# A change to a kernel

A Trainium2 kernel in raw Bass. Each change is traced through the code before it is run; then its result is given, and at the end why.

## The inputs

From the reference program:

~~~python
kernel_name = 'mk_xattn_ffn_d1_seqx_r2_d04bd8'
~~~

The reference program's inputs, by name, type and shape:

~~~text
x: float32 [4, 2048, 512]
ctx_768: float32 [4, 77, 384]
L0_xattn_Wq: float32 [512, 512]
L0_xattn_bq: float32 [512]
L0_xattn_Wk: float32 [384, 512]
L0_xattn_bk: float32 [512]
L0_xattn_Wv: float32 [384, 512]
L0_xattn_bv: float32 [512]
L0_xattn_Wo: float32 [512, 512]
L0_xattn_bo: float32 [512]
L0_ffn_expert_embeddings: float32 [8, 512]
L0_ffn_first_linear: float32 [8, 1024, 512]
L0_ffn_second_linear: float32 [8, 512, 1024]
~~~

## The kernel

This version passes the check below. Parts that the changes do not touch are left out, as marked.

~~~python
from contextlib import ExitStack
import numpy as np
import concourse.bass as bass
from concourse import mybir
F32 = mybir.dt.float32
F16 = mybir.dt.float16
BF16 = mybir.dt.bfloat16
I32 = mybir.dt.int32
U32 = mybir.dt.uint32
ALU = mybir.AluOpType
ACT = mybir.ActivationFunctionType
AX_X = mybir.AxisListType.X
RMAX = bass.bass_isa.ReduceOp.max
P = 128
SLAB = 212832
B, SEQ, D = 4, 2048, 512
N = B * SEQ
T = N // P
TG = 2
NG = T // TG
GW = TG * P
# ... lines 22 to 26 left out
E, I, CAP = 8, 1024, 1024
EPS = 1e-5
CLAMP = 10000.0
DH = 32
PSC = 1024.0
XT = 3
RT = 5
SDB = 3
XO = 5
XR = 528
XB = [2, 6, 4, 4, 8, 8, 8, 8, 8, 8]
RG = [16, 16, 16, 12, 4]
RMAXN = 16
TAIL = 55
# ... lines 41 to 51 stand in the diff
    def __init__(self, sem):
        self.sem, self.n = sem, 0
    def up(self, ins):
# ... lines 55 to 60 left out
def alternate(*gens):
    gens = list(gens)
    while gens:
        for gen in list(gens):
            try:
# ... lines 66 to 72 stand in the diff
        base = nc.sbuf_base - SLAB
        place = [base]
        def size_of(shape, dt):
            return (int(np.prod(shape[1:])) * (2 if dt in (F16, BF16) else 4) + 31) // 32 * 32
        def sb(name, shape, dt):
            t = nc.alloc_sbuf_tensor_at(name, shape, dt, offset=place[0])
            place[0] += size_of(shape, dt)
            assert place[0] <= base + SLAB, (name, place[0] - base)
            return t
        identf = sb("identf", [P, P], F32)
# ... lines 83 to 87 left out
        embs = sb("embs", [P, 4, E], F32)
        embc = sb("embc", [P, 4, E], F32)
        embm = sb("embm", [P, E], F32)
# ... lines 91 to 96 left out
        scr = sb("scr", [P, 64], F32)
        lim = sb("lim", [P, 8], F32)
        idx = sb("idx", [P, 64], I32)
        acc = sb("acc", [P, 64], F32)
# ... lines 101 to 107 left out
        w1s = [sb("w1s0", [P, 2, 4, I], F16), None]
        early1 = place[0]
# ... lines 110 to 122 left out
        xnT = sb("xnT", [P, 2, 8, GW], F16)
# ... lines 124 to 126 left out
        ph = sb("ph", [P, 2, 2, NCH * P], F16)
        pT = sb("pT", [P, 2, 2, NCH, GW], F16)
        pt_end = place[0]
        partq = sb("partq", [P, 2, GW], F32)
        parto = sb("parto", [P, 2, 2 * GW], F32)
# ... lines 132 to 139 stand in the diff
        mv2 = sb("mv2", [P, T, 2], F32)
        rs1, nm1 = mv1[:, :, 1], mv1[:, :, 0]
        nw = sb("nw", [P, 2, RMAXN], F32)
        nw2 = sb("nw2", [P, 3, RMAXN], F32)
# ... lines 144 to 161 stand in the diff
        hcf = sb("hcf", [P, RMAXN, 2], F32)
# ... lines 163 to 182 stand in the diff
        wvf = sb("wvf", [P, 3, D], F32)
        orow = sb("orow", [1, P], F32)
        bvrow = sb("bvrow", [1, D], F32)
# ... lines 186 to 189 left out
        place[0] = early1
# ... lines 191 to 193 left out
        place[0] = early2
        stage2 = sb("stage2", [P, 4096], F32)
        assert place[0] == region
        w1s[1] = sb("w1s1", [P, 2, 4, I], F16)
        w2s = [sb(f"w2s{i}", [P, 2, 8, D], F16) for i in range(2)]
# ... lines 199 to 203 left out
        ps = ctx.enter_context(nc.psum_tensor("ps", [P, 8, 512], F32))
        banks = [ps[:, i, :] for i in range(8)]
        bT, bM = banks[0], banks[7]
# ... lines 207 to 212 left out
        S = {n: ctx.enter_context(nc.semaphore(n))
             for n in " ".join((LOADS, FROM_PE, FROM_ACT, FROM_DVE, FROM_POOL)).split() + rings}
        x_t = x.rearrange("(t p) d -> t p d", p=P)
        o_t = out.rearrange("(t p) d -> t p d", p=P)
        xr_t = xrow.rearrange("(t p) d -> t p d", p=P)
        flat3 = lambda a: a.rearrange("p a b -> p (a b)")
# ... lines 219 to 224 stand in the diff
        pieces = [piece for piece in pieces if piece[3] < piece[4]]
        VB = 16 * len(pieces)
        x_batch = [(sum(XB[:b]), sum(XB[:b + 1])) for b in range(len(XB))]
        r_span = [(sum(RG[:r]), sum(RG[:r + 1])) for r in range(len(RG))]
        span_of = [r for r, n in enumerate(RG) for _ in range(n)]
        in_dve = [n <= 8 for n in RG]
# ... lines 231 to 263 left out
        def f1_count(e, n, part=None):
            return n + 1 if part == 0 else 16 * e + n + 9
        rows = lambda table, e, s: bass.IndirectOffsetOnAxis(table[:, 8 * e + s:8 * e + s + 1].bitcast(U32), 0)
        def w_parts(e, m, k):
            dst = (w1s if m == 1 else w2s)[e % 2]
            return [dst[:, a].rearrange("p c n -> p (c n)")[:, k * 1024:(k + 1) * 1024] for a in range(2)]
        def attention_done(eng):
# ... lines 271 to 280 stand in the diff
            eng.wait_ge(S["pT1"], 16 * NG)
            eng.wait_ge(S["pv"], 2 * NG)
            eng.wait_ge(S["l2a"], T)
            for i in range(XO):
                eng.wait_ge(S[f"st{i}"], 32 * ((T - 1 - i) // XO + 1))
        def sync(sp):
# ... lines 287 to 309 left out
            def store_s(R):
                t0, t1 = r_span[R]
# ... lines 312 to 323 left out
            def values_place(b, k):
                if not (0 <= b < B and 0 <= k < len(pieces)):
                    return
                n, c, h, lo, hi = pieces[k]
# ... lines 328 to 344 left out
            def x_T(e, s):
                z = s % 4
                sp.wait_ge(S["xlo"], 8 * e + s + 1)
                if s == 0:
                    sp.wait_ge(S["f1"], f1_count(e - 1, 15))
                sp.dma_start_transpose(xT[:, :, s * P:(s + 1) * P], xh[:, z, :]).then_inc(S[f"xT{z}"], 16)
            sp.dma_start(ctxs[:, :, :], ctxT.rearrange("(c p) n -> p c n", p=P)).then_inc(S["l_k"], 16)
            sp.dma_start(wkf[:, :, :], wk.rearrange("(c p) n -> p c n", p=P)).then_inc(S["l_k"], 16)
            sp.dma_start(bks[:, :], bk).then_inc(S["l_k"], 16)
            sp.dma_start(bqs[:, :], bq).then_inc(S["l_k"], 16)
# ... lines 355 to 360 stand in the diff
            sp.dma_start(bvrow[:, :], bv).then_inc(S["l_v"], 16)
            load_r(4)
# ... lines 363 to 375 stand in the diff
                    load_x(h + 14)
                if h >= 1:
# ... lines 378 to 411 left out
        def gpsimd(pool):
            chain = Count(S["chain"])
            def norm_pool(b):
                t0, t1 = x_batch[b]
# ... lines 416 to 424 left out
            def newton(v, y, h, o, times, done=None):
                for _ in range(times):
# ... lines 427 to 437 left out
                    ins = pool.tensor_tensor(o, h, y, ALU.mult)
# ... lines 439 to 487 left out
            def all_max(n, order):
                pool.wait_ge(S["amax"], order)
                pool.partition_all_reduce(scr[:, 10 + n:11 + n], scr[:, n:n + 1], P, RMAX).then_inc(S["allmax"], 1)
# ... lines 491 to 513 left out
            pool.memset(warm[:, :], 0.0).then_inc(S["made"], 1)
            pool.wait_ge(S["made"], 1)
            pool.partition_all_reduce(warm[:, 1:2], warm[:, 0:1], P, RMAX).then_inc(S["made"], 1)
            pool.memset(identf[:, :], 0.0)
            pool.memset(onesh[:, :], 1.0).then_inc(S["made"], 1)
            pool.wait_ge(S["made"], 3)
            pool.affine_select(out=identf[:, :], in_=identf[:, :], compare_op=ALU.not_equal, fill=1.0, base=0,
                               pattern=[[-1, P]], channel_multiplier=1).then_inc(S["made"], 1)
# ... lines 522 to 527 stand in the diff
            pool.memset(stt[:, :, :, :].rearrange("p a b c -> p (a b c)"), 0.0).then_inc(S["made"], 1)
            for b in range(B):
                pool.memset(vb[:, b].rearrange("p a c k -> p (a c k)").bitcast(F32), 0.0).then_inc(S["vz"], 1)
            pool.wait_ge(S["zero"], 1)
            all_max(0, 1)
# ... lines 533 to 538 stand in the diff
            second = iter(())
            for h in range(-7, T):
# ... lines 541 to 549 stand in the diff
                    if h == seed_at(b) + 1:
                        first = norm_pool(b)
# ... lines 552 to 589 left out
        def scalar(act):
# ... lines 591 to 597 left out
            def keys_place(j):
                src = ksh[32 * j:32 * j + 32, 0, :].rearrange("p (g b k) -> p g b k", g=4, b=B)
# ... lines 600 to 602 left out
            def ln1_apply(t):
# ... lines 604 to 616 left out
                src = xr[:, t, :] if t < RT else xt[:, t % XT, :]
                act.activation(xnf[:, t % 2, :], src, ACT.Identity, scale=rs1[:, t:t + 1],
                               bias=nm1[:, t:t + 1]).then_inc(S["n1"], 1)
            def tx_hi(t):
                if not 0 <= t < T:
                    return
# ... lines 623 to 628 stand in the diff
            def q_hi(G, g):
                if not 0 <= G < NG:
                    return
                n = 4 * G + g
                src = bA[q_bank(G, g)][:, 0:GW]
                if n == 0:
                    act.wait_ge(S["fact"], 1)
# ... lines 636 to 666 left out
            def o_hi(G, half):
# ... lines 668 to 670 left out
                if n == 0:
                    act.wait_ge(S["lo"], 4)
                if G >= 2 and half == 0:
                    act.wait_ge(S["o"], TG * (G - 1))
                act.wait_ge(S["pv"], n + 1)
                src = bA[1 if 2 * G + half >= TAIL + 2 else 0][:, :]
                act.copy(o_both(G, 0, half), src)
# ... lines 678 to 690 stand in the diff
                act.activation(ex[:, 0:n], dd[:, 0:n], ACT.Exp).then_inc(S["ex"], 1)
            def onehot(G):
                t0 = TG * G
                R = span_of[t0]
                j0 = t0 - r_span[R][0]
                act.wait_ge(S["sx"], R + 1)
                if G >= 4:
# ... lines 698 to 704 stand in the diff
                    for k in range(2):
                        ins = act.activation(pick[:, G % 4, j, k, :], iota[:, :], ACT.Abs, scale=-1.0,
                                             bias=row[:, k:k + 1])
                    ins.then_inc(S["bend"], 1)
                    yield
                    wide = pick[:, G % 4, j].rearrange("p k n -> p (k n)")
                    act.wait_ge(S["bend"], TG * act_ones.index(G) + j + 1)
# ... lines 712 to 714 left out
            def w_hi(e, m, k):
# ... lines 716 to 721 left out
                act.activation(w_parts(e, m, k)[0], st[:, k * 1024:(k + 1) * 1024], ACT.Copy,
                               scale=scr[:, 40 + n:41 + n]).then_inc(S[f"w{m}hi"], 1)
# ... lines 724 to 738 left out
            def h_hi(e, n, part=None):
                half, ic = divmod(n, 8)
# ... lines 741 to 776 left out
            for h in range(-7, TAIL):
                G, half = divmod(h, 2)
                Q, part = divmod(h + 9, 2)
# ... lines 780 to 787 left out
                steps(ones, 1)
# ... lines 789 to 803 stand in the diff
            for h in range(TAIL, T):
                G, half = divmod(h, 2)
# ... lines 806 to 808 left out
                o_hi(G + 1, half)
# ... lines 810 to 816 stand in the diff
                    if H in act_ones:
                        steps(onehot(H), 4)
                if h == 62:
                    act.wait_ge(S["lo"], 3)
# ... lines 821 to 860 left out
        def tensor(pe):
            free = {"T": None, "A0": None, "A1": None, "M": None}
# ... lines 863 to 884 left out
            def tx(t):
                if not 0 <= t < T:
                    return
                if free["T"]:
                    pe.wait_ge(*free["T"])
                pe.wait_ge(S["n1"], t + 1)
                for k in range(4):
# ... lines 892 to 907 stand in the diff
                if G == 0 and g == 0:
                    pe.wait_ge(S["lo"], 1)
                if g == 0:
                    pe.wait_ge(S["xTl"], TG * G + TG)
                n = q_bank(G, g)
                if free[f"A{n}"]:
                    pe.wait_ge(*free[f"A{n}"])
                for k in range(4):
                    for i, (a, b) in enumerate(PASSES):
                        ins = pe.matmul(bA[n][:, 0:GW], wqh[:, b, k, g * P:(g + 1) * P], xnT[:, G % 2, 4 * a + k, :],
                                        start=(k == 0 and i == 0), stop=(k == 3 and i == 2))
                ins.then_inc(S["q"], 1)
                free[f"A{n}"] = S["qf"], 4 * G + g + 1
            def s_mm(t):
# ... lines 922 to 932 left out
                for g in range(4):
                    if n == 0:
                        pe.wait_ge(S["qlo"], 4 * G + g + 1)
                    for i, (a, c) in enumerate(((0, 0), (0, 1), (1, 0))):
                        for j in range(4):
                            strip = slice(DH * j, DH * (j + 1))
                            ins = pe.matmul(bS[j][:, NKV * g:NKV * (g + 1)], qT[strip, G % 2, a, g, tokens],
                                            kbv(b, c)[strip, g, j, :], start=(i == 0), stop=(i == 2),
                                            tile_position=(DH * j, 0))
# ... lines 942 to 969 left out
            def o_mm(t):
# ... lines 971 to 976 left out
                if free["A0"]:
                    pe.wait_ge(*free["A0"])
                pe.matmul(bA[0][:, :], onesb[:, :], bo3[:, :], start=True, stop=False)
                for g in range(4):
                    if j == 0 and g % 2 == 0:
                        pe.wait_ge(S["olo"], 2 * G + g // 2 + 1)
                    for i, (a, b) in enumerate(((0, 0), (0, 1), (1, 0))):
                        ins = pe.matmul(bA[0][:, :], oT[:, G % 2, a, g, j * P:(j + 1) * P], woh[:, b, g, :],
# ... lines 985 to 1007 stand in the diff
                pe.wait_ge(S["mask"], R + 1)
                if R:
                    pe.wait_ge(S["pm"], R)
                if free["M"]:
                    pe.wait_ge(*free["M"])
# ... lines 1013 to 1040 left out
            def turn_first(s):
                z = (s + 1) % 4
                if s == 0:
                    pe.wait_ge(S["x1"], T)
                if s >= 4:
                    pe.wait_ge(S["xlo"], s - 3)
                elif z == 0:
                    pe.wait_ge(S["cl"], T)
# ... lines 1049 to 1054 stand in the diff
                ins.then_inc(S["gT"], 1)
            def ffn1(e, n, part=None):
                half, ic = divmod(n, 8)
                f = f1_count(e, n, part)
                first, count = (4 * half, 4) if part is None else (4 * half + 2 * part, 2)
# ... lines 1060 to 1095 left out
            pe.wait_ge(S["made"], 5)
            pe.matmul(bM[:, 0:P], onesh[:, :], trih[:, :], start=True, stop=True)
            pe.matmul(bM[:, P:P + TPB], trih[:, :], onesh[:, 0:TPB], start=True, stop=True).then_inc(S["early"], 1)
            pe.wait_ge(S["made"], 4)
            tx(0)
# ... lines 1101 to 1146 stand in the diff
                    pe.transpose(bS[0][0:1, 0:P], scr[:, 4:5], identf[:, :]).then_inc(S["w1p"], 1)
                if h == 61:
                    pe.wait_ge(S["w1y"], 1)
                    pe.matmul(bS[0][:, 0:1], xs[0:1, 0, 0:P], scr[0:1, 14:15], start=True,
# ... lines 1151 to 1157 stand in the diff
            turn_first(0)
            turn_first(1)
# ... lines 1160 to 1171 left out
        def vector(dve):
            v = Count(S["v"])
            def then(ins):
                return v.up(ins)
            def ln1_stats(t):
                if not 0 <= t < T:
                    return
                if t < RT:
                    src = xr[:, t, :]
                    dve.wait_ge(S[f"l_r{t}"], 16)
                elif t < RT + XT:
                    src = xt[:, t % XT, :]
                    dve.wait_ge(S[f"l_x{t % XT}"], 16)
                else:
                    src = xs[:, t % 2, :]
# ... lines 1187 to 1201 left out
            def norm1(b):
                t0, t1 = x_batch[b]
# ... lines 1204 to 1225 left out
            def scale_of(n, k, order, least=2.0 ** -100):
                r, m = scr[:, 10 + n:11 + n], scr[:, 20 + n:21 + n]
                dve.wait_ge(S["allmax"], order)
                then(dve.tensor_scalar(m.bitcast(I32), r.bitcast(I32), 0x7F800000, None, ALU.bitwise_and))
                yield
                dve.wait_ge(S["v"], v.n)
                then(dve.tensor_scalar(m, m, least, None, ALU.max))
                yield
                dve.wait_ge(S["v"], v.n)
                then(dve.tensor_scalar(scr[:, 50 + n:51 + n], m, 2.0 ** -k, None, ALU.mult))
                yield
                dve.wait_ge(S["v"], v.n)
                dve.reciprocal(scr[:, 40 + n:41 + n], scr[:, 50 + n:51 + n]).then_inc(S["scale"], 1)
                yield
            def abs_max(n, ap):
                return dve.tensor_reduce(scr[:, n:n + 1], ap, AX_X, ALU.max, apply_absolute_value=True)
# ... lines 1242 to 1262 left out
            def keys_place(a, j):
                src = ksh[32 * j:32 * j + 32, a, :].rearrange("p (g b k) -> p g b k", g=4, b=B)
# ... lines 1265 to 1278 left out
                dve.tensor_scalar(lim[:, 4:5], lim[:, 0:1], -1.0, None, ALU.mult).then_inc(S["fact"], 1)
# ... lines 1280 to 1318 left out
                dve.tensor_reduce(sm[:, t % 2, hs], heads(t)[:, hs, :], AX_X, ALU.add).then_inc(S["sm"], 1)
            def s_recip(t):
# ... lines 1321 to 1324 left out
                dve.wait_ge(S["sm"], 2 * t + 2)
                dve.reciprocal(rr[:, t % 2, :], sm[:, t % 2, :]).then_inc(S["r"], 1)
            def residual(t):
                if not 0 <= t < T:
                    return
                slot = t % XO
                if t == 0:
# ... lines 1332 to 1338 stand in the diff
                dve.scalar_tensor_tensor(x1[:, slot, :], bA[0][:, :], co, xr[:, t % RT, :], ALU.mult,
                                         ALU.add).then_inc(S["x1"], 1)
            def ln2_stats(t):
                if not 0 <= t < T:
                    return
                dve.wait_ge(S["x1"], t + 1)
                dve.bn_stats(st6b[:, t % 4, :], x1[:, t % XO, :]).then_inc(S["l2s"], 1)
# ... lines 1346 to 1350 left out
            def second_norms(R):
                t0, t1 = r_span[R]
                n = t1 - t0
                vv, y, h, o = nw2[:, 0, 0:n], nw2[:, 1, 0:n], nw2[:, 2, 0:n], stt[:, R % 2, 0:n, 0]
                if R >= 2:
                    dve.wait_ge(S[f"st_s{R % 2}"], 16 * (R // 2))
                if R == 0:
                    dve.wait_ge(S["made"], 5)
                dve.wait_ge(S["l2a"], t1)
                then(dve.tensor_scalar(vv, mv2[:, t0:t1, 1], EPS, None, ALU.add))
                yield
                dve.wait_ge(S["v"], v.n)
                then(dve.tensor_scalar(y.bitcast(I32), vv.bitcast(I32), 1, None, ALU.arith_shift_right))
                yield
                dve.wait_ge(S["v"], v.n)
                ins = dve.tensor_scalar(y.bitcast(I32), y.bitcast(I32), -1.0, float(0x5F3759DF), ALU.mult, ALU.add)
                if in_dve[R]:
                    then(ins)
                    yield
                    yield from newton(vv, y, h, o)
# ... lines 1371 to 1389 stand in the diff
                        yield
                dve.wait_ge(S["v"], k)
                for j in range(n):
                    k = then(dve.max_index(ix[:, j, :], m8[:, j, :], lg[:, j, :]))
                    if j % 4 == 3:
                        yield
                k = then(dve.tensor_tensor(dd[:, 0:n], m8[:, 0:n, 1], m8[:, 0:n, 0], ALU.subtract))
                yield
# ... lines 1398 to 1404 stand in the diff
                k = then(dve.tensor_copy(ef[:, 0:n, :], ix[:, 0:n, 0:2]))
                yield
                dve.wait_ge(S["v"], k)
                k = then(dve.tensor_tensor(
                    oh[:, 0:n, :, :].rearrange("p j k e -> p (j k) e"),
# ... lines 1410 to 1446 left out
            def ranking(R):
                n = RG[R]
                pos = bM[:, 128:128 + n * E].rearrange("p (j e) -> p j e", j=n)
# ... lines 1450 to 1453 left out
                dve.tensor_tensor(pm[:, 0:n, 1, :], oh[:, 0:n, 1, :], pos, ALU.mult).then_inc(S["pm"], 1)
# ... lines 1455 to 1500 left out
                dve.tensor_tensor(acc[:, :], bM[:, 256:320], acc[:, :], ALU.add).then_inc(S["acc"], len(groups))
# ... lines 1502 to 1506 left out
                    dve.tensor_tensor(acc[:, :], acc[:, :], top[:, :], ALU.add).then_inc(S["up"], 1)
# ... lines 1508 to 1513 left out
                dve.tensor_scalar(gix[:, :], idx[:, :], float(N - 1), None, ALU.min).then_inc(S["idx"], 1)
# ... lines 1515 to 1549 left out
            def w_lo(e, m, k):
                n = w_scale(e, m)
                st = stage1 if m == 1 else stage2
                hi, lo = w_parts(e, m, k)
# ... lines 1554 to 1572 left out
            def gate_scale(e):
                n1, n2 = w_scale(e, 1), w_scale(e, 2)
# ... lines 1575 to 1579 left out
            def h_lo(e, n, part=None):
                half, ic = divmod(n, 8)
# ... lines 1582 to 1607 left out
            alternate(scale_of(0, 4, 1))
            dve.wait_ge(S["scale"], 1)
            dve.tensor_scalar(bqt[:, :], bqs[:, :], sq, None, ALU.mult).then_inc(S["fact"], 1)
# ... lines 1611 to 1616 stand in the diff
                                     ALU.subtract).then_inc(S["lo"], 1)
            tx_lo(0)
            dve.wait_ge(S["hi"], 2)
            dve.scalar_tensor_tensor(ksh[:, 1, :], flat3(kf[:, :, :]), sk, ksh[:, 0, :], ALU.mult,
                                     ALU.subtract).then_inc(S["lo"], 1)
# ... lines 1622 to 1625 left out
            dve.wait_ge(S["lo"], 2)
            for j in range(4):
                keys_place(1, j)
            alternate(factors())
# ... lines 1630 to 1636 stand in the diff
            route = iter(())
            weights = iter(())
            for h in range(-7, TAIL):
# ... lines 1640 to 1645 left out
                if h in (22, 38, 54):
                    route = ranking((h - 22) // 16)
# ... lines 1648 to 1653 stand in the diff
                steps(route, 1)
                s_recip(h + 5)
# ... lines 1656 to 1658 left out
                steps(route, 1)
                ln2_aggr(h)
# ... lines 1661 to 1685 stand in the diff
                                             ALU.subtract).then_inc(S["lo"], 1)
                if h in (19, 21, 23, 35, 37, 39, 51, 53, 55):
                    steps(route, 99)
                score(h + 7)
                if h == -7:
                    dve.wait_ge(S["kvf"], 8)
# ... lines 1692 to 1695 left out
            for h in range(TAIL, T):
# ... lines 1697 to 1702 left out
                    steps(ranking(3), 99)
                s_sum(h + 5, 0)
# ... lines 1705 to 1710 stand in the diff
                if h == 60:
# ... lines 1712 to 1804 left out
def build(nc, arrays):
    aps = {}
    for name, a in arrays.items():
# ... lines 1808 to 1814 stand in the diff
    c = np.ascontiguousarray
    return {
        "x": c(g["x"].reshape(N, D)),
        "ctxT": c(g["ctx_768"].transpose(2, 0, 1).reshape(CK, B * NKV)),
        "wq": c(g["L0_xattn_Wq"]),
        "bq": c(g["L0_xattn_bq"].reshape(4, P).T),
        "wk": c(g["L0_xattn_Wk"]),
        "bk": c(g["L0_xattn_bk"].reshape(4, P).T),
        "wv": c(g["L0_xattn_Wv"]),
# ... lines 1824 to 1829 stand in the diff
    }
def kernel(**inputs):
    import concourse.bacc as bacc
    from concourse.bass_utils import run_bass_kernel_spmd
# ... lines 1834 to 1838 left out
~~~

## The check

Each version is built for the chip and then run in the instruction-level simulator with its race detector on. The run must end, and the outputs must be finite and agree with the reference within bounds. A version can fail by a data race, a semaphore race, a deadlock, NaN or inf, wrong values, a read of memory that it has not written, or a refusal by the build. The simulator fills memory that was never written with NaN and refuses most reads of bytes that still belong to an earlier tile. The race detector takes semaphore waits and drains, with what follows from them, as order. Queue order serves between TensorE's matmuls and transposes, except in the row-tile case below; on another engine it does not order a compute instruction's write after an earlier compute instruction's read, whatever the distance. It also counts as data races, when nothing orders them, two engines on one PSUM bank and 32-partition quadrant, reads included; two matmuls from different row tiles of one tiling mode into one bank and quadrant; and two Pool instructions in which different Q7 cores both read or both write the same 16 partitions, the cores being counted from each operand's start partition. A wait on an engine's compute instruction covers its earlier compute instructions. Most reads of SBUF or PSUM bytes last written under another tensor's name are refused, padding included.

## Change 1, to the kernel above

~~~diff
--- before.py
+++ after.py
@@ -41,11 +41,11 @@
 LAST = 24
 PAIRS = [(g, c) for g in range(4) for c in range(GK * g // P, (GK * (g + 1) - 1) // P + 1)]
 PASSES = ((0, 0), (1, 0), (0, 1))
-LOADS = "l_k l_wq l_v l_wo l_em l_b3 l_w1 l_w2"
-FROM_PE = "early tx q s pv o t2 lg pos inv w1p gT f1 f2"
-FROM_ACT = ("kvf n1 hi kb0 xTh qf low e rs phi of x1T bend pick ex w1hi w2hi xn xhi hhi")
+LOADS = "l_k l_wq l_v l_wo l_wt l_em l_b3 l_w1 l_w2"
+FROM_PE = "early tx q s pv o xm om ew pos inv w1p gT f1 f2"
+FROM_ACT = ("kvf n1 hi kb0 xTh qf low e rs phi of bend pick ex w1hi w2hi xn xhi hhi")
 FROM_DVE = ("v zero amax scale fact bos lo kb1 own embc lns lna seed1 normv raw mx "
-            "cl sm r xTl x1 l2s l2a seed2 lgc dd mask pm sx gd put pickv acc up idx w1x w2x w1y w1s w2s w1lo w2lo "
+            "cl sm r xTl x1 l2s l2a seed2 xe oe elo ewl dd mask pm sx gd put pickv acc up idx w1x w2x w1y w1s w2s w1lo w2lo "
             "xlo hlo y gt gs")
 FROM_POOL = "bor made vz allmax chain normp qlo olo pz pn plo n2p w1r w2r"
 class Count:
@@ -66,7 +66,7 @@
                 next(gen)
             except StopIteration:
                 gens.remove(gen)
-def xattn_moe(nc, x, ctxT, wq, bq, wk, bk, wv, bv, wo, bo, embT, w1T, w2T, out, xrow):
+def xattn_moe(nc, x, ctxT, wq, bq, wk, bk, wv, bv, wo, bo, woT, boT, embT, w1T, w2T, out, xrow):
     ctx = ExitStack()
     with ctx:
         slab = ctx.enter_context(nc.sbuf_tensor("slab", [P, SLAB], mybir.dt.uint8))
@@ -132,8 +132,18 @@
         oT_at = place[0]
         oT = sb("oT", [P, 2, 2, 4, GW], F16)
         x1 = sb("x1", [P, XO, D], F32)
-        x1T = sb("x1T", [P, 4, P], F32)
+        lg = sb("lg", [P, RMAXN, E], F32)
+        m8 = sb("m8", [P, RMAXN, E], F32)
+        ix = sb("ix", [P, RMAXN, E], U32)
+        oh = sb("oh", [P, RMAXN, 2, E], F32)
+        pm = sb("pm", [P, RMAXN, 2, E], F32)
         oT_end = place[0]
+        onesf = sb("onesf", [P, P], F32)
+        exs = sb("exs", [P, 4, 32], F16)
+        ews = sb("ews", [P, 4, 32], F16)
+        be = sb("be", [P, E], F32)
+        bob = sb("bob", [P, 4], F32)
+        xe = sb("xe", [P, 32, 32], F32)
         st6 = sb("st6", [P, 4, 6], F32)
         st6b = sb("st6b", [P, 4, 6], F32)
         mv1 = sb("mv1", [P, T, 2], F32)
@@ -144,18 +154,13 @@
         mx = sb("mx", [P, 2, HEADS], F32)
         sm = sb("sm", [P, 2, HEADS], F32)
         rr = sb("rr", [P, 2, HEADS], F32)
-        lg = sb("lg", [P, RMAXN, E], F32)
-        m8 = sb("m8", [P, RMAXN, E], F32)
-        ix = sb("ix", [P, RMAXN, E], U32)
         ef = sb("ef", [P, RMAXN, 2], F32)
         dd = sb("dd", [P, RMAXN], F32)
         ex = sb("ex", [P, RMAXN], F32)
         den = sb("den", [P, RMAXN], F32)
         gw = sb("gw", [P, RMAXN, 2], F32)
         vd = sb("vd", [P, RMAXN, 2], F32)
-        oh = sb("oh", [P, RMAXN, 2, E], F32)
         mask = sb("mask", [P, RMAXN, E], F16)
-        pm = sb("pm", [P, RMAXN, 2, E], F32)
         pk = sb("pk", [P, RMAXN, 2], F32)
         pi = sb("pi", [P, RMAXN, 2], I32)
         hc = sb("hc", [P, 2, RMAXN, 2], I32)
@@ -163,20 +168,20 @@
         stt = sb("stt", [P, 2, RMAXN, XR - D], F32)
         rowf = sb("rowf", [P, 2, RMAXN, 2], F32)
         colf = sb("colf", [P, 2, RMAXN, 2], F32)
-        pick = sb("pick", [P, 4, TG, 2, P], F16)
-        place[0] -= 4096
-        onesf = sb("onesf", [P, P], F32)
-        place[0] += 3584
-        put = sb("put", [P, 4, TG, 2, 64], F16)
         place[0] = early1 - size_of([P, 2, 4, I], F16)
         wqf = sb("wqf", [P, 4, D], F32)
         vf = sb("vf", [P, B, D], F32)
         place[0] = early1 - size_of([P, 2, 4, I], F16)
         vsh = sb("vsh", [P, 2, B, D], F16)
+        pick = sb("pick", [P, 4, TG, 2, P], F16)
+        put = sb("put", [P, 4, TG, 2, 64], F16)
+        oe = sb("oe", [P, 16, 32], F32)
+        assert place[0] <= early1
         place[0] = oT_at
         wof = sb("wof", [P, 4, D], F32)
         bos = sb("bos", [P, D], F32)
         bot = sb("bot", [P, 3, D], BF16)
+        wot = sb("wot", [P, 4, D], F32)
         assert place[0] <= oT_end
         place[0] = ph_at
         wkf = sb("wkf", [P, 3, D], F32)
@@ -219,6 +224,7 @@
         sq, sk, sv, so = (scr[:, 40 + n:41 + n] for n in range(4))
         isq, isk, isv, iso = (scr[:, 50 + n:51 + n] for n in range(4))
         co = scr[:, 34:35]
+        se = scr[:, 48:49]
         head_at = lambda place: 4 * (place % 4) + place // 4
         pieces = [(n, c, h, max(NKV * h, P * c), min(NKV * (h + 1), P * (c + 1))) for n, (g, c) in enumerate(PAIRS)
                   for h in range(4 * g, 4 * g + 4)]
@@ -271,10 +277,9 @@
             eng.wait_ge(S["sx"], len(RG))
             eng.wait_ge(S["st_s0"], 16 * 3)
             eng.wait_ge(S["st_s1"], 16 * 2)
-            eng.wait_ge(S["x1T"], T)
             eng.wait_ge(S["olo"], 2 * NG)
             eng.wait_ge(S["o"], T)
-            eng.wait_ge(S["lg"], T)
+            eng.wait_ge(S["oe"], NG)
             eng.wait_ge(S["ex"], len(RG))
             eng.wait_ge(S["pn"], T)
             eng.wait_ge(S["pT0"], 16 * NG)
@@ -355,6 +360,7 @@
             load_r(0)
             load_r(1)
             sp.dma_start(wqf[:, :, :], wq.rearrange("(c p) n -> p c n", p=P)).then_inc(S["l_wq"], 16)
+            sp.dma_start(embs[:, :, :], embT.rearrange("(c p) n -> p c n", p=P)).then_inc(S["l_em"], 16)
             load_r(2)
             load_r(3)
             sp.dma_start(wvf[:, :, :], wv.rearrange("(c p) n -> p c n", p=P)).then_inc(S["l_v"], 16)
@@ -363,13 +369,14 @@
             load_x(5)
             load_x(6)
             load_x(7)
-            sp.dma_start(embs[:, :, :], embT.rearrange("(c p) n -> p c n", p=P)).then_inc(S["l_em"], 16)
             load_s(8)
             load_s(9)
             sp.dma_start(bos[:, :], bo.partition_broadcast(P)).then_inc(S["l_wo"], 16)
             wo_j = wo.rearrange("(j g d) n -> j d g n", j=4, g=4)
             for j in range(4):
                 sp.dma_start(wof[DH * j:DH * (j + 1), :, :], wo_j[j]).then_inc(S["l_wo"], 16)
+            sp.dma_start(wot[:, :, :], woT.rearrange("(c p) n -> p c n", p=P)).then_inc(S["l_wt"], 16)
+            sp.dma_start(bob[:, :], boT).then_inc(S["l_wt"], 16)
             for h in range(-7, T):
                 p_T(h + 4)
                 if h + 14 >= RT + XT:
@@ -522,6 +529,8 @@
             pool.memset(onesf[:, :], 1.0)
             pool.memset(onesb[:, :], 1.0)
             pool.memset(bo3[:, :], 0.0)
+            pool.memset(exs[:, :, :], 0.0)
+            pool.memset(ews[:, :, :], 0.0)
             pool.affine_select(out=trih[:, :], in_=onesh[:, :], compare_op=ALU.is_ge, fill=0.0, base=0,
                                pattern=[[1, P]], channel_multiplier=-1)
             pool.memset(orow[:, :], 1.0)
@@ -533,6 +542,7 @@
             all_max(1, 2)
             q_lo(0, 0)
             q_lo(0, 1)
+            all_max(8, 3)
             q_lo(0, 2)
             q_lo(0, 3)
             first = iter(())
@@ -541,9 +551,9 @@
                 G, half = divmod(h, 2)
                 Q, part = divmod(h + 9, 2)
                 if h == -7:
-                    all_max(3, 3)
+                    all_max(3, 4)
                 if h == -6:
-                    all_max(2, 4)
+                    all_max(2, 5)
                 if h == -3:
                     bias_rows()
                 for b in range(2, len(XB)):
@@ -623,6 +633,7 @@
                 G, j = divmod(t, TG)
                 if G >= 2 and j == 0:
                     act.wait_ge(S["q"], 4 * (G - 1))
+                    act.wait_ge(S["xm"], G - 1)
                 act.wait_ge(S["tx"], t + 1)
                 act.copy(xnT[:, G % 2, 0:4, j * P:(j + 1) * P],
                          bT[:, :].rearrange("p (k n) -> p k n", k=4)).then_inc(S["xTh"], 1)
@@ -678,13 +689,6 @@
                 if n >= 2:
                     act.wait_ge(S["olo"], n - 1)
                 act.copy(parto[:, half, :], src).then_inc(S["of"], 1)
-            def t2_copy(t):
-                if not 0 <= t < T:
-                    return
-                if t:
-                    act.wait_ge(S["lg"], t)
-                act.wait_ge(S["t2"], t + 1)
-                act.copy(x1T[:, :, :].rearrange("p k n -> p (k n)"), bT[:, :]).then_inc(S["x1T"], 1)
             def second_exp(R):
                 n = RG[R]
                 act.wait_ge(S["dd"], R + 1)
@@ -698,7 +702,7 @@
                     act.wait_ge(S["inv"], G - 3)
                 if G == 0:
                     act.wait_ge(S["own"], 2)
-                    act.wait_ge(S["early"], 8)
+                    act.wait_ge(S["lo"], 3)
                 for j in range(TG):
                     row = rowf[:, R % 2, j0 + j, :]
                     n = (t0 + j) % TPB
@@ -789,15 +793,14 @@
                 r_scale(h + 5)
                 q_hi(Q, 2 * part)
                 if h == -6:
-                    act.wait_ge(S["scale"], 4)
+                    act.wait_ge(S["scale"], 5)
                     act.wait_ge(S["lo"], 1)
                     act.activation(flat3(vsh[0:NKV, 0]), flat3(vf[0:NKV, :, :]), ACT.Copy, scale=sv[0:NKV]
                                    ).then_inc(S["hi"], 1)
                 if h == -4:
-                    act.wait_ge(S["scale"], 4)
+                    act.wait_ge(S["scale"], 5)
                     act.activation(flat3(woh[:, 0]), flat3(wof[:, :, :]), ACT.Copy, scale=so).then_inc(S["hi"], 1)
                 o_hi(G + 1, half)
-                t2_copy(h)
                 q_hi(Q, 2 * part + 1)
                 steps(ones, 1)
                 p_hi(h + 5)
@@ -810,7 +813,6 @@
                 if h == 62:
                     second_exp(3)
                 p_hi(h + 5)
-                t2_copy(h)
                 if h == 55:
                     steps(ones, 4)
                 for H in ones_at(h):
@@ -892,16 +894,44 @@
                     ins = pe.transpose(bT[:, k * P:(k + 1) * P], xnf[:, t % 2, k * P:(k + 1) * P], identf[:, :])
                 ins.then_inc(S["tx"], 1)
                 free["T"] = S["xTl"], t + 1
-            def t2(t):
-                if not 0 <= t < T:
-                    return
-                if free["T"]:
-                    pe.wait_ge(*free["T"])
-                pe.wait_ge(S["x1"], t + 1)
+            def strips(out, w, src):
+                for i in range(4):
+                    for k in range(4):
+                        for a in range(2):
+                            rows = src(a, k).rearrange("p (j n) -> p j n", j=TG)[:, :, DH * i:DH * (i + 1)]
+                            ins = pe.matmul(out[DH * i:DH * (i + 1), :], w[:, k, :], rows,
+                                            start=(k == 0 and a == 0), stop=(k == 3 and a == 1),
+                                            tile_position=(0, DH * i))
+                return ins
+            def xe_mm(G):
+                if not 0 <= G < NG:
+                    return
+                if G == 0:
+                    pe.wait_ge(S["elo"], 2)
+                pe.wait_ge(S["xTl"], TG * G + TG)
+                if G:
+                    pe.wait_ge(S["xe"], G)
+                strips(bM[:, 0:64], exs, lambda a, k: xnT[:, G % 2, 4 * a + k, :]).then_inc(S["xm"], 1)
+            def oe_mm(G):
+                if not 0 <= G < NG:
+                    return
+                if G == 0:
+                    pe.wait_ge(S["ewl"], 2)
+                pe.wait_ge(S["olo"], 2 * G + 2)
+                if G:
+                    pe.wait_ge(S["oe"], G)
+                strips(bM[:, 64:128], ews, lambda a, g: oT[:, G % 2, a, g, :]).then_inc(S["om"], 1)
+            def expert_mm():
+                pe.wait_ge(S["l_wt"], 32)
+                pe.wait_ge(S["embc"], 2)
+                for g in range(4):
+                    for k in range(4):
+                        pe.matmul(bM[:, 320 + E * g:320 + E * (g + 1)], wot[:, k, g * P:(g + 1) * P], embc[:, k, :],
+                                  start=(k == 0), stop=(k == 3))
                 for k in range(4):
-                    ins = pe.transpose(bT[:, k * P:(k + 1) * P], x1[:, t % XO, k * P:(k + 1) * P], identf[:, :])
-                ins.then_inc(S["t2"], 1)
-                free["T"] = S["x1T"], t + 1
+                    ins = pe.matmul(bM[:, 352:360], bob[:, k:k + 1].to_broadcast([P, P]), embc[:, k, :],
+                                    start=(k == 0), stop=(k == 3))
+                ins.then_inc(S["ew"], 1)
             def q_mm(G, g):
                 if not 0 <= G < NG:
                     return
@@ -985,23 +1015,6 @@
                                         start=False, stop=(g == 3 and i == 2))
                 ins.then_inc(S["o"], 1)
                 free["A0"] = S["x1"], t + 1
-            def logits(t):
-                if not 0 <= t < T:
-                    return
-                R = span_of[t]
-                j = t - r_span[R][0]
-                if t == 0:
-                    pe.wait_ge(S["embc"], 2)
-                if free["M"]:
-                    pe.wait_ge(*free["M"])
-                    free["M"] = None
-                pe.wait_ge(S["x1T"], t + 1)
-                for k in range(4):
-                    ins = pe.matmul(bM[:, E * j:E * (j + 1)], x1T[:, k, :], embc[:, k, :], start=(k == 0),
-                                    stop=(k == 3))
-                ins.then_inc(S["lg"], 1)
-                if t + 1 == r_span[R][1]:
-                    free["M"] = S["lgc"], R + 1
             def rank(R):
                 n = RG[R]
                 pos = bM[:, 128:128 + n * E].rearrange("p (j e) -> p j e", j=n)
@@ -1049,6 +1062,7 @@
                 elif z == 3:
                     pe.wait_ge(S["pm"], len(RG))
                     pe.wait_ge(S["acc"], LAST)
+                    pe.wait_ge(S["oe"], NG)
                 pe.wait_ge(S["xn"], s + 1)
                 for k in range(4):
                     ins = pe.transpose(yb[z][:, k * P:(k + 1) * P], xg[:, s, k * P:(k + 1) * P], identf[:, :])
@@ -1101,46 +1115,50 @@
             values_mm(0)
             tx(1)
             values_mm(1)
-            q_mm(0, 0)
-            q_mm(0, 1)
             pe.wait_ge(S["l_em"], 16)
             pe.wait_ge(S["own"], 1)
             for k in range(4):
                 ins = pe.matmul(bM[:, 0:E], onesf[:, :], embs[:, k, :], start=(k == 0), stop=(k == 3))
             ins.then_inc(S["early"], 1)
+            q_mm(0, 0)
+            q_mm(0, 1)
             q_mm(0, 2)
             values_mm(2)
             q_mm(0, 3)
             tx(2)
+            xe_mm(0)
             values_mm(3)
             tx(3)
             for h in range(-7, TAIL):
                 G, half = divmod(h, 2)
                 Q, part = divmod(h + 9, 2)
                 H = inverted_at(h)
+                if half == 1:
+                    oe_mm(G)
                 o_mm(h)
                 if H:
                     invert(H)
                 tx(h + 11)
+                if part == 1:
+                    xe_mm(Q)
                 q_mm(Q, 2 * part)
                 pv_mm(G + 1, half)
                 s_mm(h + 7)
-                t2(h)
                 q_mm(Q, 2 * part + 1)
-                logits(h)
+                if h == -5:
+                    expert_mm()
                 if h in (21, 37, 53):
                     rank((h - 21) // 16)
             for h in range(TAIL, T):
                 G, half = divmod(h, 2)
                 H = inverted_at(h)
                 pv_mm(G + 1, half, 1)
+                if half == 1:
+                    oe_mm(G)
                 o_mm(h)
                 s_mm(h + 7)
-                if h > TAIL:
-                    logits(h - 1)
                 if H:
                     invert(H)
-                t2(h)
                 if h == 59:
                     pe.wait_ge(S["cl"], T)
                     pe.wait_ge(S["w1x"], 1)
@@ -1151,7 +1169,6 @@
                               stop=True).then_inc(S["w1p"], 1)
                 if h == 62:
                     rank(3)
-            logits(T - 1)
             invert([24, 25, 26])
             rank(4)
             invert([27, 28, 29, 30, 31])
@@ -1332,7 +1349,6 @@
                     dve.wait_ge(S["fact"], 3)
                     dve.wait_ge(S["l_b3"], 48)
                 if t >= XO:
-                    dve.wait_ge(S["t2"], t - XO + 1)
                     dve.wait_ge(S[f"st{slot}"], 32 * (t // XO))
                 dve.wait_ge(S[f"l_r{t % RT}"], 16 * (t // RT + 1))
                 dve.wait_ge(S["o"], t + 1)
@@ -1371,19 +1387,65 @@
                 else:
                     ins.then_inc(S["seed2"], 1)
                     yield
+            def xe_out(G):
+                if 0 <= G < NG:
+                    dve.wait_ge(S["xm"], G + 1)
+                    t = G % 16 * TG
+                    dve.transpose(xe[:, t:t + TG, :].rearrange("p j c -> p (j c)"), bM[:, 0:64]).then_inc(S["xe"], 1)
+            def oe_out(G):
+                if 0 <= G < NG:
+                    dve.wait_ge(S["om"], G + 1)
+                    t = G % 8 * TG
+                    dve.transpose(oe[:, t:t + TG, :].rearrange("p j c -> p (j c)"), bM[:, 64:128]
+                                  ).then_inc(S["oe"], 1)
+            def expert_scale():
+                dve.wait_ge(S["made"], 5)
+                dve.wait_ge(S["embc"], 2)
+                dve.wait_ge(S["scale"], 3)
+                dve.tensor_scalar(exs[:, :, 0:E], embc[:, :, :], se, None, ALU.mult).then_inc(S["elo"], 1)
+                dve.wait_ge(S["elo"], 1)
+                dve.scalar_tensor_tensor(exs[:, :, E:2 * E], embc[:, :, :], se, exs[:, :, 0:E], ALU.mult,
+                                         ALU.subtract).then_inc(S["elo"], 1)
+            def expert_outputs():
+                got = bM[:, 320:352].rearrange("p (g e) -> p g e", g=4)
+                k = then(dve.tensor_scalar(scr[:, 36:37], so, se, 2.0 ** -6, ALU.mult, ALU.mult))
+                then(dve.tensor_scalar(scr[:, 37:38], co, 2.0 ** 6, None, ALU.mult))
+                dve.wait_ge(S["ew"], 1)
+                dve.tensor_scalar(be[:, :], bM[:, 352:360], se, None, ALU.mult)
+                dve.wait_ge(S["v"], k)
+                dve.tensor_scalar(ews[:, :, 0:E], got, scr[:, 36:37], None, ALU.mult).then_inc(S["ewl"], 1)
+                dve.wait_ge(S["ewl"], 1)
+                dve.scalar_tensor_tensor(ews[:, :, E:2 * E], got, scr[:, 36:37], ews[:, :, 0:E], ALU.mult,
+                                         ALU.subtract).then_inc(S["ewl"], 1)
+            def logits(R):
+                t0, t1 = r_span[R]
+                n = t1 - t0
+                mine = xe[:, t0 % 32:t0 % 32 + n, :], oe[:, t0 % 16:t0 % 16 + n, :]
+                dve.wait_ge(S["xe"], t1 // TG)
+                dve.wait_ge(S["oe"], t1 // TG)
+                then(dve.reciprocal(den[:, 0:n], rs1[:, t0:t1]))
+                then(dve.tensor_tensor(lg[:, 0:n, :], mine[0][:, :, 0:E], mine[0][:, :, E:2 * E], ALU.add))
+                yield
+                then(dve.tensor_tensor(m8[:, 0:n, :], mine[1][:, :, 0:E], mine[1][:, :, E:2 * E], ALU.add))
+                dve.wait_ge(S["v"], v.n - 1)
+                k = then(dve.tensor_tensor(lg[:, 0:n, :], lg[:, 0:n, :],
+                                           den[:, 0:n].unsqueeze(2).to_broadcast([P, n, E]), ALU.mult))
+                yield
+                dve.wait_ge(S["v"], k)
+                k = then(dve.scalar_tensor_tensor(lg[:, 0:n, :], m8[:, 0:n, :], scr[:, 37:38], lg[:, 0:n, :],
+                                                  ALU.mult, ALU.add))
+                yield
+                dve.wait_ge(S["v"], k)
+                then(dve.tensor_tensor(lg[:, 0:n, :], lg[:, 0:n, :], be[:, :].unsqueeze(1).to_broadcast([P, n, E]),
+                                       ALU.add))
+                yield
             def routing(R):
                 t0, t1 = r_span[R]
                 n = t1 - t0
                 two = lambda a: a[:, 0:n, :].rearrange("p j k -> p (j k)")
-                if in_dve[R]:
-                    yield from second_norms(R)
-                dve.wait_ge(S["lg"], t1)
-                dve.tensor_copy(lg[:, 0:n, :], bM[:, 0:n * E].rearrange("p (j e) -> p j e", j=n)
-                                ).then_inc(S["lgc"], 1)
-                yield
-                if not in_dve[R]:
-                    yield from second_norms(R)
-                dve.wait_ge(S["lgc"], R + 1)
+                yield from second_norms(R)
+                yield from logits(R)
+                dve.wait_ge(S["v"], v.n)
                 for j in range(n):
                     k = then(dve.max(m8[:, j, :], lg[:, j, :]))
                     if j % 4 == 3:
@@ -1398,7 +1460,8 @@
                 if not in_dve[R]:
                     dve.wait_ge(S["n2p"], R + 1)
                 dve.wait_ge(S["v"], k)
-                dve.tensor_tensor(dd[:, 0:n], dd[:, 0:n], stt[:, R % 2, 0:n, 0], ALU.mult).then_inc(S["dd"], 1)
+                dve.scalar_tensor_tensor(dd[:, 0:n], dd[:, 0:n], scr[:, 58:59], stt[:, R % 2, 0:n, 0], ALU.mult,
+                                         ALU.mult).then_inc(S["dd"], 1)
                 then(dve.scalar_tensor_tensor(stt[:, R % 2, 0:n, 1], mv2[:, t0:t1, 0], -1.0, stt[:, R % 2, 0:n, 0],
                                               ALU.mult, ALU.mult))
                 yield
@@ -1611,6 +1674,8 @@
             dve.wait_ge(S["kvf"], 4)
             abs_max(1, flat3(kf[:, :, :])).then_inc(S["amax"], 1)
             ln1_stats(2)
+            dve.wait_ge(S["l_em"], 16)
+            abs_max(8, flat3(embs[:, :, :])).then_inc(S["amax"], 1)
             alternate(scale_of(1, 5, 2), numbers())
             dve.wait_ge(S["hi"], 1)
             dve.scalar_tensor_tensor(flat3(wqh[:, 1]), flat3(wqf[:, :, :]), sq, flat3(wqh[:, 0]), ALU.mult,
@@ -1630,7 +1695,15 @@
             for t in range(3, 8):
                 ln1_stats(t)
             alternate(norm1(1))
+            dve.wait_ge(S["early"], 8)
+            dve.tensor_scalar(embm[:, :], bM[:, 0:E], -1.0 / D, None, ALU.mult).then_inc(S["embc"], 1)
+            alternate(scale_of(8, 4, 3, 2.0 ** -50))
+            dve.wait_ge(S["embc"], 1)
+            dve.tensor_tensor(embc[:, :, :], embs[:, :, :], embm[:, :].unsqueeze(1).to_broadcast([P, 4, E]),
+                              ALU.add).then_inc(S["embc"], 1)
+            expert_scale()
             tx_lo(2)
+            xe_out(0)
             dve.wait_ge(S["l_wo"], 80)
             abs_max(3, flat3(wof[:, :, :])).then_inc(S["amax"], 1)
             tx_lo(3)
@@ -1648,6 +1721,8 @@
                     steps(route, 1)
                 s_sum(h + 5, 0)
                 residual(h)
+                if h % 2:
+                    oe_out(h // 2)
                 if H:
                     add_slots(H)
                 s_sum(h + 5, 1)
@@ -1661,25 +1736,23 @@
                 if H:
                     next_batch(H[-1])
                 steps(route, 1)
+                if h % 2 == 0:
+                    xe_out((h + 9) // 2)
                 for t in stats_at(h):
                     ln1_stats(t)
                 for b in range(2, len(XB)):
                     if h == seed_at(b):
                         steps(norm1(b), 9)
                 if h == -6:
-                    alternate(scale_of(3, 5, 3, 2.0 ** -50), scale_of(2, 4, 4, 2.0 ** -50))
+                    alternate(scale_of(3, 5, 4, 2.0 ** -50), scale_of(2, 4, 5, 2.0 ** -50))
                 if h == -5:
                     dve.wait_ge(S["hi"], 3)
                     dve.scalar_tensor_tensor(flat3(vsh[0:NKV, 1]), flat3(vf[0:NKV, :, :]), sv[0:NKV],
                                              flat3(vsh[0:NKV, 0]), ALU.mult, ALU.subtract).then_inc(S["lo"], 1)
-                    dve.wait_ge(S["early"], 8)
-                    dve.tensor_scalar(embm[:, :], bM[:, 0:E], -1.0 / D, None, ALU.mult).then_inc(S["embc"], 1)
-                    dve.wait_ge(S["embc"], 1)
-                    dve.tensor_tensor(embc[:, :, :], embs[:, :, :], embm[:, :].unsqueeze(1).to_broadcast([P, 4, E]),
-                                      ALU.add).then_inc(S["embc"], 1)
                 if h == -4:
                     dve.tensor_scalar(co, isv, iso, 1.0 / PSC, ALU.mult, ALU.mult).then_inc(S["fact"], 1)
                     bias_scaled()
+                    expert_outputs()
                 if h == -3:
                     dve.wait_ge(S["hi"], 4)
                     dve.scalar_tensor_tensor(flat3(woh[:, 1]), flat3(wof[:, :, :]), so, flat3(woh[:, 0]), ALU.mult,
@@ -1705,6 +1778,8 @@
                 s_sum(h + 5, 1)
                 s_recip(h + 5)
                 residual(h)
+                if h % 2:
+                    oe_out(h // 2)
                 ln2_stats(h)
                 ln2_aggr(h)
                 score(h + 7)
@@ -1808,7 +1883,7 @@
         aps[name] = nc.dram_tensor(name, a.shape, mybir.dt.from_np(a.dtype), kind="ExternalInput").ap()
     out = nc.dram_tensor("out_0_dram", (N, D), F32, kind="ExternalOutput").ap()
     xrow = nc.dram_tensor("xrow_dram", (N, XR), F32).ap()
-    xattn_moe(nc, *[aps[k] for k in ("x", "ctxT", "wq", "bq", "wk", "bk", "wv", "bv", "wo", "bo", "embT", "w1T",
+    xattn_moe(nc, *[aps[k] for k in ("x", "ctxT", "wq", "bq", "wk", "bk", "wv", "bv", "wo", "bo", "woT", "boT", "embT", "w1T",
                                      "w2T")], out, xrow)
 def layout(inputs):
     g = {k: np.asarray(v) for k, v in inputs.items()}
@@ -1824,6 +1899,8 @@
         "bv": c(g["L0_xattn_bv"].reshape(1, D)),
         "wo": c(g["L0_xattn_Wo"]),
         "bo": c(g["L0_xattn_bo"]),
+        "woT": c(g["L0_xattn_Wo"].reshape(4, 4, DH, D).transpose(3, 1, 0, 2).reshape(D, D)),
+        "boT": c(g["L0_xattn_bo"].reshape(4, P).T),
         "embT": c(g["L0_ffn_expert_embeddings"].T),
         "w1T": c(g["L0_ffn_first_linear"].transpose(0, 2, 1)),
         "w2T": c(g["L0_ffn_second_linear"].transpose(0, 2, 1)),
~~~

### Trace

1. Hunks in order.
- Semaphores: `l_wt xm om ew xe oe elo ewl` added; `t2 lg x1T lgc` removed. Inputs `woT`, `boT` added.
- SBUF: `x1T` removed; `lg m8 ix oh pm` move before `oT_end`; `onesf` moves to its own place after it; `exs ews be bob xe` new; `pick put oe` placed after `vsh` in the `w1s0` area; `wot` after `bot` in the `oT_at` area.
- `se = scr[:, 48:49]`; `attention_done` waits on `oe`.
- SP: `embs` load earlier; `wot`, `bob` loads. Pool: memsets of `exs`, `ews`; `all_max(8, 3)`, orders shifted.
- ACT: `xm` wait in `tx_hi`; `t2_copy` removed; `onehot` waits `lo` 3; `scale` waits raised to 5.
- PE: `strips`, `xe_mm` into `bM[:, 0:64]`, `oe_mm` into `bM[:, 64:128]`, `expert_mm` into `bM[:, 320:360]`; `logits`, `t2` removed.
- DVE: `xe_out`, `oe_out`, `expert_scale`, `expert_outputs`, `logits`; `dd` scaled by `scr[:, 58:59]`.

2. Counts. `amax` increments on DVE: n=0, 1, 8, 3, then 2, whose line is left out. Pool waits `all_max(8, 3)`, `(3, 4)`, `(2, 5)`, and `scale_of(8, 4, 3)`, `scale_of(3, 5, 4)`, `scale_of(2, 4, 5)` match. `scale` reaches 3 after n=8 and 5 after the pair. n=8 uses `scr` columns 8, 18, 28, 48, 58; `se` is 48 and its inverse 58. The counts agree.

3. Space. `wof` 8192 + `bos` 2048 + `bot` 3072 + `wot` 8192 = 21504 bytes. `oT` 8192 + `x1` 10240 + `lg m8 ix` 1536 + `oh pm` 2048 = 22016. The assert holds. `vsh` 8192 + `pick` 4096 + `put` 2048 + `oe` 2048 = 16384, the size of `w1s0` (2·4·1024·2). It fits exactly. The slab total cannot be formed.

4. Aliases. `wot` occupies bytes 13312 to 21504 from `oT_at`, over `x1` slots 2 to 4 and `lg` to `pm`. `expert_mm` reads it; DVE waits `ew` 1 at h=-4, and `residual(2)` follows at h=2, so that wait closes it. `vf` occupies bytes 8192 to 16384, under `pick put oe`. DVE reads `vf` at h=-5 and increments `lo` to 3, on which `onehot` waits. `oe_out(0)` at h=1 follows `hi` 3 (ACT's read) and later `v` waits on DVE. Ordered.

5. Zeroing. `exs`, `ews` memsets precede the `stt` memset that increments `made`; `expert_scale` waits `made` 5, which covers earlier Pool instructions. Columns 16:32 are therefore zeros when `strips` reads them.

6. Is the new moving operand sound? `rows` is `[P, 2, 32]` with step 128 inside a partition, the output 32 partitions by 64 columns at tile column `DH * i`. The start partition matches the tile position. `dve.transpose` works on 32×32 blocks, giving token i·32+n of tile j on partition i·32+n, the expert index along the free dimension, which is the layout `logits` reads. How the builder treats a PSUM source for `dve.transpose`, or the broadcast `bob` as stationary operand, the Trainium skill does not say.

7. Bank 7, prologue. The Trainium skill, "PSUM — Partial Sum Buffer", states that two engines on one bank and quadrant collide even at disjoint columns, so every PE write of `bM` must be ordered against every DVE read of it.
- `embs` sum into `bM[:, 0:E]`; DVE reads after `early` 8. `xe_mm(0)` waits `elo` 2, later on DVE than that read. Ordered.
- `xe_out(0)` waits `xm` 1; `xe_mm(1)` at h=-6 (Q=1, part=1) waits `xe` 1. Ordered.

8. Bank 7, `expert_mm` at PE h=-5. DVE runs `xe_out(1)` at its h=-6, reading `bM[:, 0:64]`. `expert_mm` itself waits only `l_wt` 32 and `embc` 2. Earlier in that trip come `tx(6)` and `s_mm(2)`. `score(1)` follows `xe_out(1)` in DVE's h=-6, so a wait in `s_mm(2)` on the score of tile 1 would close it; those lines are left out. Left open.

9. Bank 7, `xe_mm(2)` at PE h=-4 (Q=2, part=1). It writes `bM[:, 0:64]` on all four quadrants. DVE runs `expert_outputs` in its h=-4, reading `bM[:, 352:360]` and `bM[:, 320:352]`. The code order on DVE in that trip is `xe_out(2)` under `if h % 2 == 0`, then `expert_outputs` under `if h == -4`. `xe_out(2)` waits `xm` 3, so the reads follow `xe_mm(2)`. The next PE write is at h=-3: `oe_mm(-2)` returns. At h=-2 `xe_mm(3)` waits `xe` 3, which precedes `expert_outputs`, and `xTl` 8; `s_mm(4)` at PE h=-3 would need `score(3)`, after `expert_outputs`, through unseen lines. Likely ordered.

10. Bank 7, steady state. For odd h, PE runs `oe_mm(G)` first in the trip; for even h, `xe_mm` after `tx`. DVE runs `oe_out` after `residual(h)` for odd h and `xe_out` for even h.
- h=1: `oe_mm(0)` against `xe_out(4)` at DVE h=0. Waits: `ewl` 2, `olo` 2; neither covers it. PE's earlier instructions are those of h=0, with `s_mm(7)`. `score(7)` needs `s_mm(7)`, so `s_mm(7)` can depend at most on `score(6)` at DVE h=-1, earlier than `xe_out(4)`. `q_mm` waits `xTl` `TG * G + TG` and `qf`; `xe_mm(4)` already waited `xTl` 10, so that increment cannot follow `xe_out(4)`, which waits `xm` 5. `o_mm(0)` waits on `free["A0"]`, from before. `olo` 2 is Pool's, after ACT's `o_hi(0, 1)` at h=-1, which precedes `q_hi(4, 1)` and depends on `pv` 2 from PE h=-1. `xe_out(4)` follows `xe_mm(4)` of PE h=0, so every increment PE waits on would have to come after it. On DVE, `xe_out(4)` also follows `residual(0)`; DVE's later increments in that trip are `lns`, `lna` and the score of tile 7, and the printed PE waits name none of these before `oe_mm(0)`. `pv_mm(1, 0)` consumes tile 2's probabilities, made long before.
- So the write to `bM[:, 64:128]` and the read of `bM[:, 0:64]` are unordered on one bank and all quadrants.
- h=2: `xe_mm(5)` against `oe_out(0)`. `o_mm(2)` waits `free["A0"]`, which may by then hold a later wait than `x1` 2, through `pv_mm(1, 1)` in left-out lines. `xe_mm` waits `xe` 5, not `oe`; `xTl` 13, on which `tx(13)` waits just before it, may cover it, depending on where `tx_lo` stands.
- Middle trip h=21: `oe_mm(10)` waits `oe` 10 (DVE h=19) while `xe_out(14)` runs at DVE h=20. The same gap. The last is h=53 with `xe_out(30)`; `xe_out(31)` at h=54 meets `oe_mm(27)` at h=55.

11. Removed waits. `logits` carried `free["M"]` and `x1T` waits, which kept PE's `bM` writes apart from DVE's reads in `ranking` and `add_slots`. `xe_mm` and `oe_mm` wait on neither `pm` nor `acc`, and `rank` no longer receives `lgc`. These are further possible conflicts from h=21 on. Dropping `t2` in `residual` is safe, as PE reads `x1` only through removed code among the printed lines.

12. Weighing. The layout and counts hold. A build refusal of the PSUM transpose or the broadcast operand is possible but unsupported by any printed rule. The unordered pair `xe_out(4)` and `oe_mm(0)` on bank 7 is shown by printed waits, recurs every group and does not depend on timing; the later bank 7 gaps rank below it. The forecast is a PSUM bank conflict.

Verdict before the run: it fails with a data race (chance of passing: 12 in 100).

### Result

The version failed with a data race.

~~~text
PsumBankConflict: PSUM bank conflict (core 0): PE WRITE(ps) and the earlier DVE READ(ps) both use PSUM bank 7, partitions 0-31, and nothing orders them: the earlier instruction is DVE instruction #212 and engine PE is only synchronized with DVE instructions through #208.
Prior Instruction I-21115 : DVE StreamTranspose wait:S[xm]>=5 out=[dt.float32@xe_103_set+256:[[1024, 128], [1, 64]]] in=[dt.float32@ps_set+3584:[[4096, 128], [1, 64]]]  update:S[xe]++1
Current Instruction I-6950 :  PE Matmult wait:S[olo]>=2 out=[dt.float32@ps_set+3648:[[4096, 32], [1, 64]]] in=[dt.float16@oT_91_set:[[4096, 128], [128, 2], [1, 32]], dt.float16@ews_100_set:[[128, 128], [1, 32]]] start_tensor_calc=True stop_tensor_calc=False tile_size=(128, 32) tile_position=(0, 0) 
~~~

## Trying a fix

Step 10 found it: DVE #212 is `xe_out(4)`, the `xm` 5 transpose, and the PE write with `olo` 2 is `oe_mm(0)`, synchronized only through DVE #208. Step 11 holds too. Every bank 7 writer must wait for all outstanding readers, `rank` and `invert` included.

~~~diff
--- before.py
+++ after.py
@@ -862,5 +862,9 @@
                             w_hi(e + 1, 1, s - 1)
         def tensor(pe):
-            free = {"T": None, "A0": None, "A1": None, "M": None}
+            free = {"T": None, "A0": None, "A1": None, "M": None, "xe": None, "oe": None, "pm": None}
+            def wait_bM():
+                for name in ("xe", "oe", "pm", "M"):
+                    if free[name]:
+                        pe.wait_ge(*free[name])
             def keys_mm(g):
                 if g == 0:
@@ -910,7 +914,7 @@
                     pe.wait_ge(S["elo"], 2)
                 pe.wait_ge(S["xTl"], TG * G + TG)
-                if G:
-                    pe.wait_ge(S["xe"], G)
+                wait_bM()
                 strips(bM[:, 0:64], exs, lambda a, k: xnT[:, G % 2, 4 * a + k, :]).then_inc(S["xm"], 1)
+                free["xe"] = S["xe"], G + 1
             def oe_mm(G):
                 if not 0 <= G < NG:
@@ -919,7 +923,7 @@
                     pe.wait_ge(S["ewl"], 2)
                 pe.wait_ge(S["olo"], 2 * G + 2)
-                if G:
-                    pe.wait_ge(S["oe"], G)
+                wait_bM()
                 strips(bM[:, 64:128], ews, lambda a, g: oT[:, G % 2, a, g, :]).then_inc(S["om"], 1)
+                free["oe"] = S["oe"], G + 1
             def expert_mm():
                 pe.wait_ge(S["l_wt"], 32)
@@ -1020,4 +1024,6 @@
                 pos = bM[:, 128:128 + n * E].rearrange("p (j e) -> p j e", j=n)
                 pe.wait_ge(S["mask"], R + 1)
+                wait_bM()
+                free["pm"] = S["pm"], R + 1
                 if R:
                     pe.wait_ge(S["pm"], R)
@@ -1138,4 +1144,5 @@
                 o_mm(h)
                 if H:
+                    wait_bM()
                     invert(H)
                 tx(h + 11)
@@ -1159,4 +1166,5 @@
                 s_mm(h + 7)
                 if H:
+                    wait_bM()
                     invert(H)
                 if h == 59:
@@ -1170,4 +1178,5 @@
                 if h == 62:
                     rank(3)
+            wait_bM()
             invert([24, 25, 26])
             rank(4)
~~~

Before `oe_mm(0)`, PE now waits for `xe` 5, and the other patched writers wait for `xe`, `oe` and `pm` likewise. The awaited DVE reads stand before anything printed that needs the waiting write, so no printed cycle forms. Cover of `add_slots` rests on `invert` likely setting `free["M"]`. A deadlock through left-out waits, or a later fault outside bank 7 that the first one hid, remains possible. Chance of passing: 66 in 100.

The patched version passed the check.

The run confirms that the added waits order the named pair and build no deadlock; the patched version was not run on a chip. The patch cures the fault. "Every bank 7 writer" is not what was patched: `expert_mm` has no `wait_bM()` before it, and `ewl` 2 is not recorded before `xe_mm(3)`. The run reported neither of these. The message bears out step 10 only: that step 11 holds too was not shown by it. That `invert` sets `free["M"]` is a guess at left-out lines. No run tested the `rank`, `invert` or `pm` hunks alone.

## Why change 1 failed

The Trainium skill, "PSUM — Partial Sum Buffer", decides the case: two engines on one bank and quadrant must be ordered, even at disjoint columns. On a chip such an overlap raises `PSUM_COLLISION` and mostly gives the reader wrong data. Before the change, `logits` waited on `free["M"]` and on `x1T`, which followed `residual` on DVE, and DVE copied the logits once per round, signalled by `lgc`. After the change, `oe_mm` waited on `oe`, the read of its own columns, and on nothing that follows `xe_out`, the read of other columns of the same bank.

The trace in hindsight. One detail of step 10 is false: `pv_mm(1, 0)` takes the probabilities of tiles 2 and 3, not of tile 2 alone. `half` selects a pair of `g` over all `GW` tokens of the group, as `parto[:, half, :]` (`2 * GW` wide) and the wait on `olo` `2 * G + g // 2 + 1` show. The conclusion of the step stands. Its exclusion of indirect orders through `s_mm(7)` and `pv_mm(1, 0)` rested on left-out lines; the message confirms it. Steps 2, 8 and 9 also rested on left-out lines.

Step 6's doubt is settled for the build: it accepted the PSUM transpose and the broadcast `bob`. The pairs of steps 8 and 9 were not reported, and the patched version passed with no wait added for `expert_mm` or for the reads in `expert_outputs`, so other waits likely order them. For step 11, the patched version prints a `pm` wait; one on `acc` comes only if `invert` leaves it in `free["M"]`. No run shows whether either was missing.

To carry over. When a change adds a second matmul stream into other columns of a PSUM bank that DVE reads, check that each PE write is ordered against every DVE access to that bank and quadrant, directly or through other waits, and not only against the reader of its own columns.
